# A change to a kernel

A Trainium2 kernel in Tile for eight cores. Each change is traced through the code before it is run; then its result is given, and at the end why.

## The inputs

From the reference program:

~~~python
kernel_name = 'mk_recurrent_d1_jaxref_r4_39b83b'
_drawn_inputs = setup_float32
def setup_float32(seed: int=0):
    np.random.seed(seed)
    _w = jnp.asarray
    def _L0_attn_setup():
        import jax, jax.numpy as jnp
        import numpy as np
        import math
        DIM = 256
        HEADS = 16
        HEAD_DIM = DIM // HEADS
        B, N = (1, 1024)
        key = jax.random.key(0)
        k1, k2, k3, k4 = jax.random.split(key, 4)
        content = jax.random.normal(k1, (B, N, DIM), dtype=jnp.float32)
        Wq = jnp.eye(DIM, dtype=jnp.float32) + 0.02 * jax.random.normal(k2, (DIM, DIM), dtype=jnp.float32)
        Wk = jnp.eye(DIM, dtype=jnp.float32) + 0.02 * jax.random.normal(k3, (DIM, DIM), dtype=jnp.float32)
        Wv = jnp.eye(DIM, dtype=jnp.float32) + 0.02 * jax.random.normal(k4, (DIM, DIM), dtype=jnp.float32)
        return {'content': content, 'Wq': Wq, 'Wk': Wk, 'Wv': Wv}
    _L0_attn_in = _L0_attn_setup()
    def _L0_ffn_setup():
        import jax, jax.numpy as jnp
        import numpy as np
        BLOCK = 16
        _GRID = jnp.array([0.0, 0.5, 1.0, 1.5, 2.0, 3.0, 4.0, 6.0], dtype=jnp.float32)
        _MID = jnp.array([0.25, 0.75, 1.25, 1.75, 2.5, 3.5, 5.0], dtype=jnp.float32)
        def fp4_quant_dequant(x):
            shape = x.shape
            xb = x.reshape(shape[:-1] + (shape[-1] // BLOCK, BLOCK))
            scale = jnp.max(jnp.abs(xb), axis=-1, keepdims=True) / 6.0
            scale = jnp.maximum(scale, jnp.float32(1e-12))
            xn = xb / scale
            idx = jnp.searchsorted(_MID, jnp.abs(xn))
            q = _GRID[idx] * jnp.sign(xn) * scale
            return q.reshape(shape)
        def fp4_linear(x, w):
            xq = fp4_quant_dequant(x)
            wq = fp4_quant_dequant(w)
            return jnp.einsum('bsk,nk->bsn', xq, wq)
        key = jax.random.key(0)
        k1, k2, k3, k4 = jax.random.split(key, 4)
        H, I = (256, 704)
        x = jax.random.normal(k1, (4, 1024, H), dtype=jnp.float32)
        w_gate = jax.random.normal(k2, (I, H), dtype=jnp.float32) * 0.02
        w_up = jax.random.normal(k3, (I, H), dtype=jnp.float32) * 0.02
        w_down = jax.random.normal(k4, (H, I), dtype=jnp.float32) * 0.02
        return {'x': x, 'w_gate': w_gate, 'w_up': w_up, 'w_down': w_down}
    _L0_ffn_in = _L0_ffn_setup()
    _d = {'L0_attn_content': _L0_attn_in['content'], 'L0_attn_Wq': _L0_attn_in['Wq'], 'L0_attn_Wk': _L0_attn_in['Wk'], 'L0_attn_Wv': _L0_attn_in['Wv'], 'L0_ffn_w_gate': _L0_ffn_in['w_gate'], 'L0_ffn_w_up': _L0_ffn_in['w_up'], 'L0_ffn_w_down': _L0_ffn_in['w_down']}
    _x0 = _d['L0_attn_content']
    _d['L0_attn_content'] = jax.random.normal(jax.random.fold_in(jax.random.key(0), 1), (4, 2048, 256), dtype=_x0.dtype)
    del _x0
    return _d
def setup_float32(seed=0):
    import zlib
    import numpy as np
    out = dict(_drawn_inputs(seed))
    spreads = {}
    factors = {'L0_attn_Wq': 8.0,
     'L0_attn_Wk': 8.0,
     'L0_attn_Wv': 8.0,
     'L0_ffn_w_gate': 8.0,
     'L0_ffn_w_up': 8.0,
     'L0_ffn_w_down': 8.0}
    for name, (base, spread) in spreads.items():
        noise = np.random.default_rng([zlib.crc32(name.encode()), seed]).standard_normal(out[name].shape)
        drawn = base * np.exp(spread * noise) if base else spread * noise
        out[name] = jnp.asarray(drawn.astype(out[name].dtype))
    for name, factor in factors.items():
        out[name] = (out[name] * factor).astype(out[name].dtype)
    return out
def setup_inputs():
    return {k: jnp.asarray(v).astype(jnp.bfloat16) for k, v in setup_float32(0).items()}
~~~

## The kernel

This version passes the check below. Parts that the changes do not touch are left out, as marked.

~~~python
from concourse import mybir
import concourse.bass as bass
dt = mybir.dt
A = mybir.AluOpType
AF = mybir.ActivationFunctionType
AX = mybir.AxisListType
EN = mybir.EngineType
BF, F16, F32, U32 = dt.bfloat16, dt.float16, dt.float32, dt.uint32
ALL = [list(range(8))]
SHIFT = 60.0
AUX = 16.0
NQ, NT = 5, 3
NB = 48
WS = 64.0
def input_shard_spec():
    return {
        "L0_attn_content": (("core_a", "core_b"), None, None),
        "L0_attn_Wq": (None, "hbm"),
        "L0_attn_Wk": (None, "hbm"),
        "L0_attn_Wv": (None, "hbm"),
        "L0_ffn_w_gate": ("hbm", None),
        "L0_ffn_w_up": ("hbm", None),
        "L0_ffn_w_down": (None, "hbm"),
    }
def kernel(tc, ins, outs):
# ... lines 26 to 28 left out
    V, S, T, G = nc.vector, nc.scalar, nc.tensor, nc.gpsimd
    xd = x[0, :, :].rearrange("(t p) f -> p t f", p=128)
    RW = (128, 128, 96)
# ... lines 32 to 40 left out
    ):
        xs = cp.tile([128, 16, 256], BF, name="xs", tag="E4")
        for c in range(4):
            (nc.sync, nc.scalar)[c % 2].dma_start(out=xs[:, 4 * c : 4 * c + 4, :], in_=xd[:, 4 * c : 4 * c + 4, :])
        wraw = cp.tile([128, 2, 3, 128], BF, name="wraw", tag="wq1")
        for i, n in enumerate(("L0_attn_Wk", "L0_attn_Wq", "L0_attn_Wv")):
            G.dma_start(out=wraw[:, :, i, :], in_=ins[n][:, :].rearrange("(k p) c -> p k c", p=128))
        wgr = cp.tile([128, 2, 3, 256], BF, name="wgr")
# ... lines 49 to 54 left out
        wdr = cp.tile([128, 2, 352], BF, name="wdr")
        nc.sync.dma_start(out=wdr[:, 0, :], in_=ins["L0_ffn_w_down"][bass.ds(j * 128, 128), :])
        nc.sync.dma_start(out=wdr[:, 1, :], in_=ins["L0_ffn_w_down"][bass.ds(128 - j * 128, 128), :])
        xres = cp.tile([128, 16, 128], BF, name="xres")
# ... lines 59 to 61 left out
        id16 = cp.tile([128, 128], F16, name="id16")
        idbf = cp.tile([128, 128], BF, name="idbf")
        idf = cp.tile([128, 128], F32, name="idf")
        tri = cp.tile([128, 128], BF, name="tri")
        eps = cp.tile([128, 1], F32, name="eps")
        wpad = cp.tile([128, 2, 2, 2, 4, 32], F16, name="wpad")
        wkv = cp.tile([128, 2, 2, 128], F16, name="wkv")
        va = cp.tile([128, 16, 8, 17], BF, name="va")
        mp = [cp.tile([128, 8, 4, 32], F16, name=f"mp{i}") for i in range(2)]
        ksp = cp.tile([128, 2, 4, 32], F16, name="ksp")
        blk = cp.tile([128, 4], BF, name="blk")
        hq = [cp.tile([128, 2, 384], BF, name=f"hq{i}") for i in range(NT)]
        kb = cp.tile([128, 1], F32, name="kb")
        V.memset(eps[:], 1e-5)
        G.memset(idf[:], 1.0)
        G.affine_select(out=idf[:], in_=idf[:], pattern=[[-1, 128]], base=0, channel_multiplier=1,
                        compare_op=A.is_equal, fill=0.0)
        V.memset(wpad[:], 0.0)
        idv = idf[:].rearrange("p (h r) -> p h r", h=4)
        dume = cp.tile([128, 1], F32, name="dume")
        xn = cp.tile([128, 16, 256], F16, name="xn", tag="E0")
        xnT = cp.tile([128, 2, 2048], F16, name="xnT", tag="E1")
        KT = cp.tile([128, 2, 2048], F16, name="KT")
        QT = cp.tile([128, 2, 2048], F16, name="QT")
        ktok = cp.tile([128, 16, 128], F16, name="ktok")
        k2 = cp.tile([128, 16, 64], F32, name="k2", tag="E2")
        st = cp.tile([128, 16, 6], F32, name="st")
        mv = cp.tile([128, 16, 2], F32, name="mv")
        sd = cp.tile([128, 16], F32, name="sd")
        rstd = cp.tile([128, 16], F32, name="rstd")
        nmr = cp.tile([128, 16], F32, name="nmr")
        nk = cp.tile([128, 16, 8], F32, name="nk")
        nmx = cp.tile([128, 4], F32, name="nmx")
        oh = cp.tile([128, 16, 4], F16, name="oh")
        kso = cp.tile([128, 16, 4, 16], F16, name="kso")
        ksT = cp.tile([128, 2, 128], F16, name="ksT")
        s16 = cp.tile([128, 16, 8, 16], BF, name="s16")
        gg = cp.tile([128, 16, 128], BF, name="gg")
        def stats(c):
            for t in range(4 * c, 4 * c + 4):
                V.bn_stats(out=st[:, t, :], in_=xs[:, t, :])
            for t in range(4 * c, 4 * c + 4):
                V.bn_aggr(out=mv[:, t, :], in_=st[:, t, :])
        def sqrt(c):
            cs = slice(4 * c, 4 * c + 4)
            S.activation(sd[:, cs], mv[:, cs, 1], AF.Sqrt, bias=eps[:], scale=1.0)
        def norm(c):
            cs = slice(4 * c, 4 * c + 4)
            V.reciprocal(rstd[:, cs], sd[:, cs])
            V.scalar_tensor_tensor(out=nmr[:, cs], in0=mv[:, cs, 0], scalar=-1.0, in1=rstd[:, cs], op0=A.mult, op1=A.mult)
            for u in range(4):
                t = 4 * c + u
                (V if u < (2 if c == 3 else 1) else G).tensor_scalar(out=xn[:, t, :], in0=xs[:, t, :], scalar1=rstd[:, t : t + 1],
                                                  scalar2=nmr[:, t : t + 1], op0=A.mult, op1=A.add)
        hp = {}
        def trans(c):
            p = hp["t", c] = pm.tile([128, 2, 512], F16, name="pt", tag=("mi", "acc")[c % 2])
            for u in range(4):
                for k in range(2):
                    T.transpose(p[:, k, 128 * u : 128 * u + 128], xn[:, 4 * c + u, 128 * k : 128 * k + 128], id16[:])
        def evac_x(c):
            S.copy(xnT[:, :, 512 * c : 512 * c + 512], hp["t", c][:])
        def proj_T(o, i, g, c):
            for k in range(2):
                T.matmul(o, lhsT=wpad[:, k, i, g, :, :].rearrange("p h r -> p (h r)"),
                         rhs=xnT[:, k, 512 * c : 512 * c + 512], start=(k == 0), stop=(k == 1))
        def proj_tok(o, i, c):
            for u in range(4):
                for k in range(2):
                    T.matmul(o[:, 128 * u : 128 * u + 128], lhsT=xnT[:, k, 512 * c + 128 * u : 512 * c + 128 * u + 128],
                             rhs=wkv[:, k, i, :], start=(k == 0), stop=(k == 1))
        def evac_K(o, g, c):
            S.activation(KT[:, g, 512 * c : 512 * c + 512], o, AF.Identity, bias=kb[:], scale=1.0)
        def evac_V(o, c):
            S.copy(va[:, 4 * c : 4 * c + 4, :, 0:16], o.rearrange("p (t h d) -> p t h d", t=4, d=16))
        def ktok_pe(c, o):
            hp["k", c] = o
            proj_tok(o, 0, c)
        def ktok_out(c):
            p = hp["k", c].rearrange("p (t f) -> p t f", t=4)
            S.activation(k2[:, 4 * c : 4 * c + 4, :], p[:, :, 0:64], AF.Square)
            S.copy(ktok[:, 4 * c : 4 * c + 4, :], p)
        def sel_norm(g, c):
            V.tensor_reduce(out=nk[:, 4 * c : 4 * c + 4, 4 * g : 4 * g + 4],
                            in_=k2[:, 4 * c : 4 * c + 4, :].rearrange("p t (h d) -> p t h d", d=16), op=A.add, axis=AX.X)
        def pick(g, E):
            nkg = nk[:, :, 4 * g : 4 * g + 4]
            V.tensor_reduce(out=nmx[:], in_=nkg.rearrange("p t h -> p h t"), op=A.max, axis=AX.X)
            V.tensor_tensor(out=oh[:], in0=nkg, in1=nmx[:].unsqueeze(1).to_broadcast([128, 16, 4]), op=A.is_ge)
            E.tensor_tensor(out=kso[:], in0=ktok[:, :, 64 * g : 64 * g + 64].rearrange("p t (h d) -> p t h d", d=16),
                            in1=oh[:].unsqueeze(3).to_broadcast([128, 16, 4, 16]), op=A.mult)
        def pick_sum(g, hs):
            with nc.allow_low_precision(reason="one key per row is selected: a sum of one non-zero term"):
                V.tensor_reduce(out=ksp[:, g, hs, 0:16], in_=kso[:, :, hs, :].rearrange("p t h d -> p h d t"), op=A.add, axis=AX.X)
        def sel_T(g, p):
            T.transpose(p, ksp[:, g, :, :].rearrange("p h r -> p (h r)"), id16[:])
        units = [(0, 0), (0, 1), (0, 2), (0, 3), (1, 0), (1, 1), (1, 2), (1, 3)]
        class StandIn:
            def __init__(self, ns, m):
                self.g, qt = units[ns[0]]
                self.n = n = 4 * len(ns)
                self.m = m
                self.mx = wp.tile([128, 4, n], F32, name="mx", tag="mx")
                self.sel = wp.tile([128, 4, n], F32, name="sel", tag="sel")
                self.pr = cp.tile([128, 128 * n], BF, name="pr", tag="pr")
                self.c0 = 512 * qt
                self.cs = slice(512 * qt, 512 * qt + 128 * n)
            def prod(self):
                V.tensor_tensor(out=self.pr[:], in0=QT[:, self.g, self.cs], in1=KT[:, self.g, self.cs], op=A.mult)
            def self_pe(self, p):
                for q0 in range(self.n):
                    T.matmul(p[:, q0, :], lhsT=self.pr[:, 128 * q0 : 128 * q0 + 128], rhs=blk[:], start=True, stop=True)
            def self_out(self, p):
                V.tensor_scalar(out=self.sel[:], in0=p.rearrange("p q h -> p h q"), scalar1=-1.0 / AUX, scalar2=None, op0=A.mult)
            def s1_pe(self, p, h, half):
                for q0 in range(4):
                    b = self.c0 + 512 * half + 128 * q0
                    T.matmul(p[:, q0, :], lhsT=QT[32 * h : 32 * h + 32, self.g, b : b + 128],
                             rhs=ksT[32 * h : 32 * h + 32, self.g, :], start=True, stop=True, tile_position=(32 * h, 0))
            def s1_max(self, p, h, half):
                V.tensor_reduce(out=self.mx[:, h, 4 * half : 4 * half + 4], in_=p, op=A.max, axis=AX.X)
            def small(self):
                m = self.m
                n = self.n
                V.scalar_tensor_tensor(out=self.mx[:], in0=self.mx[:], scalar=-1.0 / AUX, in1=self.sel[:], op0=A.mult, op1=A.min)
                mq = self.mx[:].rearrange("p h q -> p q h")
                V.tensor_scalar(out=self.mx[:], in0=self.mx[:], scalar1=-SHIFT / AUX, scalar2=-60000.0, op0=A.add, op1=A.max)
                V.tensor_copy(m[:, 0:n, :, 16], mq)
                V.tensor_tensor(out=m[:, 0:n, :, 17], in0=mq, in1=m[:, 0:n, :, 16], op=A.subtract)
            def mp_T(self, p):
                for q0 in range(self.n):
                    T.transpose(p[:, 128 * q0 : 128 * q0 + 128], self.m[:, q0, :, :].rearrange("p h r -> p (h r)"), id16[:])
            def add(self, p):
                o = QT[:, self.g, self.cs]
                V.tensor_tensor(out=o, in0=p, in1=o, op=A.add)
        si = StandIn([0], mp[0])
        def head():
            wr = lambda i, g: wraw[:, :, i, 64 * g : 64 * g + 64].rearrange("p k (h d) -> p k h d", d=16)
            def wcopy(g):
                for k in range(2):
                    S.copy(wpad[:, k, 0, g, :, 0:16], wr(0, g)[:, k])
                    S.activation(wpad[:, k, 1, g, :, 0:16], wr(1, g)[:, k], AF.Copy, scale=0.25)
            S.copy(id16[:], idf[:])
            stats(0)
            sqrt(0)
            S.copy(wkv[:, :, 0, :], wraw[:, :, 0, :])
            stats(1)
            V.tensor_reduce(out=kb[:], in_=idv[:, :, 16:20], op=A.add, axis=AX.XY)
            blkf = cp.tile([128, 4], F32, name="blkf")
            V.tensor_reduce(out=blkf[:], in_=idv[:, :, 0:16], op=A.add, axis=AX.X)
            norm(0)
            G.tensor_copy(blk[:], blkf[:])
            V.tensor_scalar(out=kb[:], in0=kb[:], scalar1=AUX, scalar2=None, op0=A.mult)
            trans(0)
            sqrt(1)
# ... lines 217 to 220 left out
            p = ps.tile([128, 3, 512], F32, name="pj", tag="sc")
            p2 = ps.tile([128, 3, 512], F32, name="pj", tag="sc")
# ... lines 223 to 236 left out
            ktok_pe(2, p[:, 2, :])
            proj_T(p2[:, 1, :], 0, 0, 0)
            evac_x(3)
            ktok_out(2)
            ktok_pe(3, p2[:, 0, :])
            ktok_out(3)
            proj_T(p2[:, 2, :], 1, 0, 0)
            S.copy(QT[:, 0, 0:512], p2[:, 2, :])
            evac_K(p2[:, 1, :], 0, 0)
            p = ps.tile([128, 3, 512], F32, name="pj", tag="sc")
            for c in range(1, 4):
                proj_T(p[:, c - 1, :], 0, 0, c)
            S.copy(wkv[:, :, 1, :], wraw[:, :, 2, :])
            S.activation(KT[:, 0, 512:2048], p[:].rearrange("p a f -> p (a f)"), AF.Identity, bias=kb[:], scale=1.0)
            for c in range(3):
# ... lines 252 to 255 left out
            sel_norm(0, 3)
            pick(0, V)
            pick_sum(0, slice(0, 4))
            si.prod()
            S.activation(dume[:], eps[:], AF.Exp)
            G.memset(va[:, :, :, 16:17], 1.0)
            pk = pm.tile([128, 128], F16, name="pks", tag="mi")
            sel_T(0, pk[:])
            V.tensor_copy(ksT[:, 0, :], pk[:])
            psf = pm.tile([128, 4, 4], F32, name="psf", tag="acc")
            si.self_pe(psf[:])
            si.self_out(psf[:])
            for h in range(2):
                p1 = pm.tile([128, 4, 128], F32, name="s1", tag=("mi", "acc")[h])
                si.s1_pe(p1[:], h, 0)
                si.s1_max(p1[:], h, 0)
            p1 = ps.tile([128, 2, 4, 128], F32, name="s1", tag="sc")
            for h in range(2, 4):
                si.s1_pe(p1[:, h - 2, :, :], h, 0)
            V.tensor_reduce(out=si.mx[:, 2:4, 0:4], in_=p1[:], op=A.max, axis=AX.X)
            wcopy(1)
            p2 = ps.tile([128, 3, 512], F32, name="pj", tag="sc")
            proj_T(p2[:, 2, :], 1, 0, 1)
            S.copy(QT[:, 0, 512:1024], p2[:, 2, :])
            for c in range(2):
                proj_tok(p2[:, c, :], 1, c)
            for c in range(2):
                evac_V(p2[:, c, :], c)
            si.small()
            pq = pm.tile([128, 512], F16, name="pmT", tag="mi")
            si.mp_T(pq[:])
            si.add(pq[:])
            G.tensor_copy(idbf[:], idf[:])
            G.memset(tri[:], 1.0)
            G.affine_select(out=tri[:], in_=tri[:], pattern=[[1, 128]], base=0, channel_multiplier=-1,
                            compare_op=A.is_ge, fill=0.0)
            for t_ in hq:
                G.memset(t_[:], 0.0)
        wgT = cp.tile([128, 2, 2, 352], F16, name="wgT")
        wdT = cp.tile([128, 3, 256], BF, name="wdT")
        xqT = cp.tile([128, 2, 2048], F16, name="xqT")
        left = {"q": NQ, "t": NT}
        def pool_lag(cost):
            state["pool"] = max(state["pool"], state["dve"]) + cost
            state["rt"] = state["pool"]
            return 0
        def take(q, t):
            while left["q"] < q or left["t"] < t:
                yield "D", 0, 1
            left["q"] -= q
            left["t"] -= t
        def quant(jobs, post, pool):
            js = []
            up = 1.0 + 2.0**-21
            tot = sum(jb[3] for jb in jobs) * 16
            for dst, src, P, nb, v in jobs:
                am = qp.tile([128, NB], F32, name="am", tag="am")[:, 0:nb]
                sc = qp.tile([128, NB], F32, name="qsc", tag="sc")[:, 0:nb]
                iv = qp.tile([128, NB], F32, name="qiv", tag="iv")[:, 0:nb]
                if v is None:
                    v = qp.tile([128, NB, 16], F32, name="qv", tag="qv")[:, 0:nb, :]
                m = qp.tile([128, NB, 16], F32, name="qm", tag="qm")[:, 0:nb, :]
                bc = lambda a, P=P, nb=nb: a[0:P, :].unsqueeze(2).to_broadcast([P, nb, 16])
                js.append((dst.rearrange("p (b e) -> p b e", e=16) if len(dst.shape) < 3 else dst.rearrange("p n (b e) -> p n b e", e=16), src.rearrange("p (b e) -> p b e", e=16), P, am, sc, iv, v, m, bc))
            N = len(js)
            for d, s3, P, am, sc, iv, v, m, bc in js:
                V.tensor_reduce(out=am[0:P, :], in_=s3, op=A.max, axis=AX.X, apply_absolute_value=True)
            yield "D", 1.1 * tot + 60 * N, 0
            for d, s3, P, am, sc, iv, v, m, bc in js:
                V.tensor_scalar(out=iv[0:P, :], in0=am[0:P, :], scalar1=up / 6.0, scalar2=up * 1e-12, op0=A.mult, op1=A.max)
                V.tensor_scalar(out=sc[0:P, :], in0=am[0:P, :], scalar1=-post / 6.0, scalar2=-post * 1e-12, op0=A.mult, op1=A.min)
            yield "D", 190 * N, 0
            for d, s3, P, am, sc, iv, v, m, bc in js:
                V.reciprocal(iv[0:P, :], iv[0:P, :])
                G.tensor_tensor(out=v[0:P], in0=s3, in1=bc(iv), op=A.mult)
            yield "D", 350 * N, pool_lag(2.1 * tot)
            for d, s3, P, am, sc, iv, v, m, bc in js:
                V.tensor_scalar(out=m[0:P].bitcast(U32), in0=v[0:P].bitcast(U32), scalar1=0x7F800000, scalar2=0x00400000,
                                op0=A.bitwise_and, op1=A.bitwise_or)
            yield "D", 0.55 * tot + 60 * N, 0
            for d, s3, P, am, sc, iv, v, m, bc in js:
                V.tensor_scalar(out=m[0:P], in0=m[0:P], scalar1=1.5, scalar2=2.0**22, op0=A.max, op1=A.mult)
            yield "D", 0.55 * tot + 60 * N, 0
            for k, (d, s3, P, am, sc, iv, v, m, bc) in enumerate(js):
                E = G if pool else V
# ... lines 341 to 353 left out
        def mi(shape, dtype, name):
            return pm.tile(shape, dtype, name=name, tag="mi")
        lock = set()
        done = set()
        def g_gate_up(i):
            wq = cp.tile([128, 3, 256], F16, name="wq", tag=f"wq{i}")
# ... lines 360 to 370 left out
        def g_down():
            wq2 = cp.tile([128, 2, 352], BF, name="wq2", tag="wq0")
# ... lines 373 to 383 left out
        def g_xq(c):
            xq = wp.tile([128, 4, 256], F16, name="xq", tag="xq")
            yield from take(2, 0)
            jobs = []
            for u in range(2):
                x32 = qp.tile([128, NB, 16], F32, name="x32", tag="qv")[:, 0:32, :]
# ... lines 390 to 405 left out
        def g_tok(t2):
# ... lines 407 to 411 left out
            th = qp.tile([128, NB, 16], F32, name="th", tag="qv")[:, 0:44, :]
            gt = tp.tile([128, 2, 352], F32, name="gt", tag="gt")
# ... lines 414 to 445 left out
            hT = wp.tile([128, 2, 3, 128], BF, name="hT", tag="hT")
            V.tensor_copy(hT[:], p[:])
            if c not in yo:
                yo[c] = wp.tile([128, 4, 128], F32, name="yo", tag="yo")
                yp[c] = wp.tile([128, 4, 128], BF, name="yp", tag="yp")
# ... lines 451 to 463 left out
        def g_y(c):
# ... lines 465 to 469 left out
            ye = cp.tile([128, 8, 512], BF, name="ye", tag=f"E{c % 2}")
# ... lines 471 to 477 left out
            ys = wp.tile([128, 512], F32, name="ys", tag="ys")
# ... lines 479 to 482 left out
            ty = cp.tile([128, 512], F32, name="ty", tag="ty")
# ... lines 484 to 489 left out
        def g_proj():
            def one(i, g, c):
                p = mi([128, 512], F32, "pj2")
                proj_T(p[:], i, g, c)
                return p
            for c in range(2, 4):
                if c > 2:
                    yield "P", 870, 0
                p = one(1, 0, c)
                yield "E", 600, 1
                V.tensor_copy(QT[:, 0, 512 * c : 512 * c + 512], p[:])
                done.add(f"q{c}")
                yield "P", 870, 0
                p = mi([128, 512], F32, "pj2")
                proj_tok(p[:], 1, c)
                yield "E", 600, 1
                V.tensor_copy(va[:, 4 * c : 4 * c + 4, :, 0:16], p[:].rearrange("p (t h d) -> p t h d", t=4, d=16))
                done.add(f"v{c}")
        def g_proj1():
            def one(i, g, c):
                p = mi([128, 512], F32, "pj2")
                proj_T(p[:], i, g, c)
                return p
            for c in range(4):
                yield "P", 870, 0
                p = one(0, 1, c)
                yield "E", 600, 1
                V.tensor_scalar(out=KT[:, 1, 512 * c : 512 * c + 512], in0=p[:], scalar1=kb[:], scalar2=None, op0=A.add)
            for c in range(4):
                yield "P", 870, 0
                p = one(1, 1, c)
                yield "E", 600, 1
                V.tensor_copy(QT[:, 1, 512 * c : 512 * c + 512], p[:])
            done.add("proj")
        def g_sel1():
            for c in range(4):
# ... lines 526 to 541 left out
            V.tensor_copy(ksT[:, 1, :], p[:])
            done.add("sel")
        def g_standin(k):
            s = StandIn(groups[k], mp[k % 2])
            n = s.n
            yield "D", 0, 0
            s.prod()
            yield "D", 135 * n + 60, 0
            yield "P", 27 * n, 2
            p = mi([128, n, 4], F32, "psf")
            s.self_pe(p[:])
            yield "E", 80, 1
            s.self_out(p[:])
            for _ in range(n):
                h, half = yield "Q", 0, 0
                p = mi([128, 4, 128], F32, "s1")
                s.s1_pe(p[:], h, half)
                yield "F", 600, 0
                s.s1_max(p[:], h, half)
            yield "D", 0, 1
            s.small()
            yield "D", 300, 0
            yield "P", 108 * n, 2
            p = mi([128, 128 * n], F16, "pmT")
            s.mp_T(p[:])
            yield "E", 70 * n + 60, 1
            s.add(p[:])
            done.update(f"s{u}" for u in groups[k])
        dall = cp.tile([128, 8, 16], F32, name="dall")
        flags = cp.tile([128, 2], F32, name="flags")
        def check_range(us, o):
            d = dall[:, us, :].rearrange("p u f -> p (u f)")
            n = 16 * (us.stop - us.start)
            cl = cp.tile([128, n], F32, name="cl", tag=f"cl{n}")
            V.tensor_scalar(out=cl[:], in0=d, scalar1=1e-30, scalar2=1e34, op0=A.max, op1=A.min)
            V.tensor_tensor(out=cl[:], in0=cl[:], in1=d, op=A.not_equal)
            V.tensor_reduce(out=o, in_=cl[:], op=A.max, axis=AX.X)
        pieces = [[0, 4], [1, 5], [3], [2, 6], [7]]
        unit_done = set()
        hold = {}
        def store(e, qt, g0, W):
            for b in range(4):
                for jj in range(2):
                    c0 = 128 * jj + 64 * g0
                    nc.sync.dma_start(
                        out=out[b, 512 * qt : 512 * qt + 512, c0 : c0 + W].rearrange("(q p) c -> p q c", p=128),
                        in_=e[:, 2 * b + jj, 0 : 4 * W].rearrange("p (q c) -> p q c", q=4))
        def g_emit(ps_):
            g0, qt = units[ps_[0]]
            W = 64 * len(ps_)
            sl = slice(4 * qt, 4 * qt + 4)
            cs = slice(64 * g0, 64 * g0 + W)
            last = ps_ == pieces[-1]
            X = 2 if last else 0
            o = cp.tile([128, 4 * W + X], BF, name="o16", tag=f"o{ps_[0]}")
            e = cp.tile([128, 8, 4 * W + X], BF, name="ev", tag=("E2", "E3", "ev3", "E4", "ev4")[pieces.index(ps_)])
            o3 = o[:, 0 : 4 * W].rearrange("p (q c) -> p q c", q=4)
            V.tensor_tensor(out=o3, in0=s16[:, sl, :, :].rearrange("p q h d -> p q (h d)")[:, :, cs], in1=gg[:, sl, cs], op=A.mult)
            if last:
                check_range(slice(7, 8), flags[:, 1:2])
                V.tensor_copy(o[:, 4 * W : 4 * W + 2], flags[:])
# ... lines 603 to 605 left out
            yield "D", 600, 0
            while lock:
                yield "D", 0, 1
            lock.add(1)
# ... lines 610 to 618 left out
        def order(qt):
            zone = list(range(4 * qt, 4 * qt + 4))
            rest = [k for k in range(16) if k not in zone]
            return rest[:4] + zone + rest[4:]
        items = [(u, kb_, h) for u in range(8) for kb_ in order(units[u][1]) for h in range(4)]
        tiles = [items[i : i + 3] for i in range(0, len(items), 3)]
        accs, masks, touched = {}, {}, set()
        def make_masks(i, pt, only=None):
            for n, (u, kb_, h) in enumerate(tiles[i]):
                if only is not None and u != only:
                    continue
                z = kb_ - 4 * units[u][1]
                if 0 <= z <= 3:
                    md = mdp.tile([128, 128], BF, name="md", tag="md")
                    V.tensor_tensor(out=md[:], in0=pt[:, n, 128 * z : 128 * z + 128], in1=tri[:], op=A.mult)
                    masks[u, kb_, h] = md
                    state["dve"] += 137
        def av(u, kb_, h, P):
            g, qt = units[u]
            hh = 4 * g + h
            if u not in accs:
                accs[u] = pm.tile([128, 4, 4, 17], F32, name="acc", tag="acc")
            acc = accs[u]
            od = order(qt)
            for q0 in range(4):
                z = kb_ - 4 * qt - q0
                st_ = u not in touched
                touched.add(u)
                last = kb_ == od[-1] and h == 3 and q0 == 3
                lhs = P[:, 128 * q0 : 128 * q0 + 128]
                if z < 0:
                    T.matmul(acc[:, q0, h, :], lhsT=lhs, rhs=va[:, kb_, hh, :], start=st_, stop=last, skip_group_check=True)
                else:
                    T.matmul(acc[:, q0, h, 16:17], lhsT=lhs, rhs=va[:, kb_, hh, 16:17], start=st_, stop=last, skip_group_check=True)
                if z == 0:
                    T.matmul(acc[:, q0, h, 0:16], lhsT=masks[u, kb_, h][:], rhs=va[:, kb_, hh, 0:16], start=False, stop=False,
                             skip_group_check=True)
            return kb_ == od[-1] and h == 3
        def finish_unit(u):
            g, qt = units[u]
            acc = accs[u]
            D = dall[:, u, :].rearrange("p (q h) -> p q h", h=4)
            V.tensor_copy(D, acc[:, :, :, 16])
            rd = wp.tile([128, 4, 4], F32, name="rd", tag="rd")
            V.reciprocal(rd[:], D)
            V.tensor_tensor(out=s16[:, 4 * qt : 4 * qt + 4, 4 * g : 4 * g + 4, :], in0=acc[:, :, :, 0:16],
                            in1=rd[:].unsqueeze(3).to_broadcast([128, 4, 4, 16]), op=A.mult)
            unit_done.add(u)
            if u == 6:
                check_range(slice(0, 7), flags[:, 0:1])
        class Task:
            def __init__(self, gen, start=0, bank=False):
                self.gen, self.kind, self.cost, self.ready, self.bank = gen, "D", 0, start, bank
                self.rt = 0.0
        tasks = []
        state = {"bank": None, "dve": 0.0, "pe": 0.0, "act": 0.0, "pool": 3000.0, "free": 0.0, "bank_pe": 0.0, "q": False, "rt": 0.0}
        exp_end = {-1: 0.0, -2: 0.0}
        EXP = 1340.0
        TOL = 150.0
        DT = 1150.0
        def resume(tk, i, arg=None):
            try:
                kind, cost, lag = tk.gen.send(arg) if arg is not None else next(tk.gen)
            except StopIteration:
                if state["bank"] is tk:
                    state["bank"] = None
                tasks.remove(tk)
                tk.kind = ""
                return
            if kind in "DPQ" and state["bank"] is tk:
                state["bank"] = None
                state["free"] = state["dve"]
            if kind == "D":
                state["dve"] += cost
            tk.rt = max(state["rt"], state["dve"] if kind in "PR" else 0.0)
            state["rt"] = 0.0
            tk.kind, tk.cost, tk.ready = kind, cost, i + lag
        def dve_turn(i, kinds, budget):
            again = True
            while again:
                again = False
                for tk in list(tasks):
                    if tk.kind in kinds and tk.ready <= i and (tk.kind != "D" or state["dve"] < budget and tk.rt <= state["dve"] + 100):
                        if tk.kind in "EF":
                            state["dve"] = max(state["dve"], state["bank_pe"]) + tk.cost
                        if tk.kind == "A":
                            state["act"] += 600
                        resume(tk, i)
                        again = tk.kind == "D" and tk.cost > 0 or again
        def fits(tk, i):
            return max(state["pe"], state["free"], tk.rt) + tk.cost + 563 <= max(state["act"], exp_end[i]) + TOL
        def use_pe(tk):
            state["pe"] = max(state["pe"], state["free"], tk.rt) + tk.cost
            state["bank_pe"] = state["pe"]
        def free_heads(i):
            return set(range(4)) - {h for _, _, h in tiles[i]} if i < n_t else set(range(4))
        def pe_turn(i):
            tk = state["bank"]
            if tk is not None:
                if tk.kind == "R" and tk.ready <= i and fits(tk, i):
                    use_pe(tk)
                    resume(tk, i)
                return
            q = next((tk for tk in tasks if tk.kind == "Q" and tk.ready <= i + 1), None)
            p = next((tk for tk in [proj] + tasks if tk.kind == "P" and tk.ready <= i and fits(tk, i)), None)
            if q and p is not proj and state["free"] < max(state["act"], exp_end[i]) and (not p or not state["q"] or q.due - i < 2 * len(s1_left[id(q)]) + 12):
                state["bank"] = q
                state["q"] = True
            elif p:
                state["bank"] = p
                use_pe(p)
                state["q"] = False
                resume(p, i)
        def row_turn(i):
            tk = state["bank"]
            if tk is not None and tk.kind == "Q":
                h = min(s1_left[id(tk)], key=lambda a: (a[0] not in free_heads(i), a))
                s1_left[id(tk)].remove(h)
                state["pe"] = max(state["pe"], state["free"]) + 190
                state["bank_pe"] = state["pe"]
                resume(tk, i, h)
        proj = Task(g_proj())
        proj.kind, proj.cost = "P", 870
        tasks.append(proj)
        started = {0}
        groups = [[0], [1], [2, 3], [4, 5], [6, 7]]
        queue = [g_gate_up(0), g_gate_up(1), g_xq(0), g_proj1(), g_down(), g_sel1()]
        for t in range(8):
            if t % 2 == 0 and t // 2 < 3:
                queue.append(g_xq(t // 2 + 1))
            queue.append(g_tok(t))
# ... lines 750 to 752 left out
        emitted = 0
        pend = []
        n_t = len(tiles)
        fin_q = []
        ptiles = {}
        need_first = [min(i for i, it in enumerate(tiles) if any(a[0] == u for a in it)) for u in range(8)]
        s1_left = {}
        with tc.manual_schedule(engines={EN.PE, EN.Activation, EN.DVE, EN.Pool}):
            head()
            i = 0
            while True:
                live = i < n_t
                if not live:
                    exp_end[i] = exp_end[i - 1] + EXP
                base = exp_end[i - 2]
                state["pe"] = max(state["pe"], base)
                state["dve"] = max(state["dve"], base - 500)
                if live:
                    for k in range(1, len(groups)):
                        g, q = units[groups[k][0]][0], units[groups[k][-1]][1]
                        if k not in started and need_first[groups[k][0]] - (22 if len(groups[k]) < 2 else 42) <= i and ({"proj", "sel"} <= done if g else q < 2 or f"q{q}" in done):
                            started.add(k)
                            tk = Task(g_standin(k), i)
                            tk.due = need_first[groups[k][0]]
                            s1_left[id(tk)] = {(h, f) for h in range(4) for f in range(len(groups[k]))}
                            tasks.insert(0, tk)
                    sc = ps.tile([128, len(tiles[i]), 512], F32, name="sct", tag="sc")
                    for m, (u, kb_, h) in enumerate(tiles[i]):
                        g, qt = units[u]
                        assert u == 0 or f"s{u}" in done, (u, i)
                        T.matmul(sc[:, m, :], lhsT=KT[32 * h : 32 * h + 32, g, 128 * kb_ : 128 * kb_ + 128],
                                 rhs=QT[32 * h : 32 * h + 32, g, 512 * qt : 512 * qt + 512], start=True, stop=True,
                                 tile_position=(32 * h, 0))
                    pt = ppool.tile([128, len(tiles[i]), 512], BF, name="P", tag="P")
                    state["pe"] += 563
                    state["act"] = exp_end[i] = max(state["act"], state["pe"]) + EXP
                row_turn(i)
                if live:
                    pend.append((i, pt))
                    ptiles[i] = pt
                for u, i0 in fin_q:
                    if u not in unit_done:
                        finish_unit(u)
                        state["pe"] = state["dve"] = max(state["dve"], av_end) + 900
                while pend and (pend[0][0] <= i - 4):
                    ii, pp_ = pend[0]
                    stop = False
                    its = list(enumerate(tiles[ii]))
                    for n, (u, kb_, h) in its:
                        if (ii, n) in touched:
                            continue
                        if u not in accs and u > 0 and u - 1 not in unit_done:
                            stop = True
                            break
                        touched.add((ii, n))
                        assert kb_ < 8 or f"v{kb_ // 4}" in done
                        if av(u, kb_, h, pp_[:, n, :]):
                            fin_q.append((u, i))
                    if stop:
                        break
                    pend.pop(0)
                    state["pe"] += 327
                av_end = state["pe"]
                if live:
                    S.activation(pt[:], sc[:], AF.Exp)
                if state["bank_pe"] <= max(state["dve"], base - 200):
                    dve_turn(i, "E", 0)
                if i - 2 in ptiles:
                    state["dve"] = max(state["dve"], base)
                    make_masks(i - 2, ptiles.pop(i - 2))
                if state["bank"] is not None and state["bank"].kind in "EF" and state["bank"].ready <= i:
                    dve_turn(i, "D", state["bank_pe"] - 150)
                    dve_turn(i, "EF", 0)
                while len(ffn_tasks) < 8 and queue:
                    tk = Task(queue.pop(0), i)
                    ffn_tasks.append(tk)
                    tasks.append(tk)
                ffn_tasks = [t for t in ffn_tasks if t in tasks]
                dve_turn(i, "D", base + (DT if not fin_q or fin_q[-1][1] < i else 700))
                pe_turn(i)
                dve_turn(i, "A", 0)
                ffn_tasks = [t for t in ffn_tasks if t in tasks]
                if emitted < len(pieces) and f"g{units[pieces[emitted][0]][1]}" in done and set(pieces[emitted]) <= unit_done:
                    tasks.insert(0, Task(g_emit(pieces[emitted]), i))
                    emitted += 1
                i += 1
                if not live and not pend and not tasks and not queue and emitted == len(pieces):
                    break
                assert i < 1000
        e = hold["e"]
        fr = cp.tile([128, 1], BF, name="fr")
        V.tensor_reduce(out=fr[:], in_=e[:, :, e.shape[2] - 2 :], op=A.max, axis=AX.XY)
        pf = pm.tile([1, 1], F32, name="pf", tag="mi")
        T.matmul(pf[:], lhsT=fr[:], rhs=va[:, 0, 0, 16:17], start=True, stop=True)
        fi = cp.tile([1, 1], dt.int32, name="fi")
        V.tensor_copy(fi[:], pf[:])
        unsafe = nc.values_load(fi[0:1, 0:1], min_val=0, max_val=1024)
        def recompute(u):
            g, qt = units[u]
            rt = cp.tile([128, 4, 4, 2], F32, name="rt", tag="rt")
            rm = cp.tile([128, 4, 4], F32, name="rm", tag="rm")
            m = mp[0]
            G.memset(m[:], 0.0)
            for h in range(4):
                for q0 in range(4):
                    b = 512 * qt + 128 * q0
                    for f in range(2):
                        p = ps.tile([128, 2, 512], F32, name="sf", tag="sc")
                        for k in range(2):
                            c = 1024 * f + 512 * k
                            T.matmul(p[:, k, :], lhsT=QT[32 * h : 32 * h + 32, g, b : b + 128],
                                     rhs=KT[32 * h : 32 * h + 32, g, c : c + 512], start=True, stop=True, tile_position=(32 * h, 0))
                        V.tensor_reduce(out=rt[:, h, q0, f : f + 1], in_=p[:], op=A.max, axis=AX.XY)
            V.tensor_reduce(out=rm[:], in_=rt[:], op=A.max, axis=AX.X)
            V.tensor_scalar(out=rm[:], in0=rm[:], scalar1=-1.0 / AUX, scalar2=None, op0=A.mult)
            rq = rm[:].rearrange("p h q -> p q h")
            V.tensor_copy(m[:, 0:4, :, 18], rq)
            V.tensor_tensor(out=m[:, 0:4, :, 19], in0=rq, in1=m[:, 0:4, :, 18], op=A.subtract)
            p = pm.tile([128, 512], F16, name="pmT", tag="mi")
            for q0 in range(4):
                T.transpose(p[:, 128 * q0 : 128 * q0 + 128], m[:, q0, :, :].rearrange("p h r -> p (h r)"), id16[:])
            o = QT[:, g, 512 * qt : 512 * qt + 512]
            V.tensor_tensor(out=o, in0=p[:], in1=o, op=A.add)
            for i in range(n_t):
                its = [(n, it) for n, it in enumerate(tiles[i]) if it[0] == u]
                if not its:
                    continue
                sc = ps.tile([128, 3, 512], F32, name="sct", tag="sc")
                pt = ppool.tile([128, 3, 512], BF, name="P", tag="P")
# ... lines 882 to 891 left out
        with tc.If(unsafe > 0):
# ... lines 893 to 896 left out
            for ps_ in pieces:
                g0, qt = units[ps_[0]]
                W = 64 * len(ps_)
                sl = slice(4 * qt, 4 * qt + 4)
                cs = slice(64 * g0, 64 * g0 + W)
                o = cp.tile([128, 4, W], BF, name="of", tag="o0")
                e = cp.tile([128, 8, 4 * W], BF, name="ef", tag="E2")
# ... lines 904 to 911 left out
~~~

## The check

Each version is built for the chip and then run in the instruction-level simulator with its race detector on. The run must end, and the outputs must be finite and agree with the reference within bounds. A version can fail by a data race, a semaphore race, a deadlock, NaN or inf, wrong values, a read of memory that it has not written, or a refusal by the build. The simulator fills memory that was never written with NaN and refuses most reads of bytes that still belong to an earlier tile. Tile gives a tile its slot at its first write; tiles of one tag take their slots in the order in which the code first writes them, while other ready work may be reordered; a deadlock over slots is found when the kernel is built.

## Change 1, to the kernel above

~~~diff
--- before.py
+++ after.py
@@ -67,6 +67,7 @@
         wpad = cp.tile([128, 2, 2, 2, 4, 32], F16, name="wpad")
         wkv = cp.tile([128, 2, 2, 128], F16, name="wkv")
         va = cp.tile([128, 16, 8, 17], BF, name="va")
+        vz = cp.tile([128, 17], BF, name="vz")
         mp = [cp.tile([128, 8, 4, 32], F16, name=f"mp{i}") for i in range(2)]
         ksp = cp.tile([128, 2, 4, 32], F16, name="ksp")
         blk = cp.tile([128, 4], BF, name="blk")
@@ -259,6 +260,8 @@
             si.prod()
             S.activation(dume[:], eps[:], AF.Exp)
             G.memset(va[:, :, :, 16:17], 1.0)
+            G.memset(vz[:], 0.0)
+            G.memset(vz[:, 16:17], 1.0)
             pk = pm.tile([128, 128], F16, name="pks", tag="mi")
             sel_T(0, pk[:])
             V.tensor_copy(ksT[:, 0, :], pk[:])
@@ -276,9 +279,9 @@
             wcopy(1)
             p2 = ps.tile([128, 3, 512], F32, name="pj", tag="sc")
             proj_T(p2[:, 2, :], 1, 0, 1)
-            S.copy(QT[:, 0, 512:1024], p2[:, 2, :])
             for c in range(2):
                 proj_tok(p2[:, c, :], 1, c)
+            S.copy(QT[:, 0, 512:1024], p2[:, 2, :])
             for c in range(2):
                 evac_V(p2[:, c, :], c)
             si.small()
@@ -649,7 +652,7 @@
                 if z < 0:
                     T.matmul(acc[:, q0, h, :], lhsT=lhs, rhs=va[:, kb_, hh, :], start=st_, stop=last, skip_group_check=True)
                 else:
-                    T.matmul(acc[:, q0, h, 16:17], lhsT=lhs, rhs=va[:, kb_, hh, 16:17], start=st_, stop=last, skip_group_check=True)
+                    T.matmul(acc[:, q0, h, :], lhsT=lhs, rhs=vz[:], start=st_, stop=last, skip_group_check=True)
                 if z == 0:
                     T.matmul(acc[:, q0, h, 0:16], lhsT=masks[u, kb_, h][:], rhs=va[:, kb_, hh, 0:16], start=False, stop=False,
                              skip_group_check=True)
@@ -671,10 +674,13 @@
                 self.gen, self.kind, self.cost, self.ready, self.bank = gen, "D", 0, start, bank
                 self.rt = 0.0
         tasks = []
-        state = {"bank": None, "dve": 0.0, "pe": 0.0, "act": 0.0, "pool": 3000.0, "free": 0.0, "bank_pe": 0.0, "q": False, "rt": 0.0}
+        state = {"bank": None, "dve": 0.0, "pe": 0.0, "act": 0.0, "pool": 3000.0, "free": 0.0, "bank_pe": 0.0, "q": False, "rt": 0.0, "cols": 0.0}
+        WARM = 0.65
+        BUSY = 1300
         exp_end = {-1: 0.0, -2: 0.0}
-        EXP = 1340.0
-        TOL = 150.0
+        EXP = 1331.0
+        LAT = 180.0
+        TOL = 300.0
         DT = 1150.0
         def resume(tk, i, arg=None):
             try:
@@ -700,16 +706,28 @@
                 for tk in list(tasks):
                     if tk.kind in kinds and tk.ready <= i and (tk.kind != "D" or state["dve"] < budget and tk.rt <= state["dve"] + 100):
                         if tk.kind in "EF":
-                            state["dve"] = max(state["dve"], state["bank_pe"]) + tk.cost
+                            state["dve"] = max(state["dve"], state["bank_pe"] + LAT) + tk.cost
                         if tk.kind == "A":
                             state["act"] += 600
                         resume(tk, i)
                         again = tk.kind == "D" and tk.cost > 0 or again
         def fits(tk, i):
-            return max(state["pe"], state["free"], tk.rt) + tk.cost + 563 <= max(state["act"], exp_end[i]) + TOL
+            end = max(state["pe"], state["free"] + LAT, tk.rt + LAT) + WARM * tk.cost
+            return end + 370 + LAT <= max(state["act"], exp_end[i]) + TOL
         def use_pe(tk):
-            state["pe"] = max(state["pe"], state["free"], tk.rt) + tk.cost
+            state["pe"] = max(state["pe"], state["free"] + LAT, tk.rt + LAT) + WARM * tk.cost
+            state["cols"] += 1.18 * tk.cost
             state["bank_pe"] = state["pe"]
+        def keep_warm(sc):
+            n = int(BUSY - state["cols"])
+            state["cols"] = 384 + 204
+            w = wpad[:, 0, :, :, :, :].rearrange("p a b h r -> p (a b h r)")
+            while n > 0:
+                T.matmul(sc[:, 0, 0 : min(n, 512)], lhsT=w[:, 0:128], rhs=w[:, 0 : min(n, 512)], start=True, stop=True)
+                state["pe"] += min(n, 512) / 1.95
+                n -= 512
+        def diag(i):
+            return sum(0 <= kb_ - 4 * units[u][1] <= 3 for u, kb_, _ in tiles[i]) if 0 <= i < n_t else 0
         def free_heads(i):
             return set(range(4)) - {h for _, _, h in tiles[i]} if i < n_t else set(range(4))
         def pe_turn(i):
@@ -734,7 +752,8 @@
             if tk is not None and tk.kind == "Q":
                 h = min(s1_left[id(tk)], key=lambda a: (a[0] not in free_heads(i), a))
                 s1_left[id(tk)].remove(h)
-                state["pe"] = max(state["pe"], state["free"]) + 190
+                state["pe"] = max(state["pe"], state["free"] + LAT) + 150
+                state["cols"] += 128
                 state["bank_pe"] = state["pe"]
                 resume(tk, i, h)
         proj = Task(g_proj())
@@ -765,7 +784,7 @@
                 if not live:
                     exp_end[i] = exp_end[i - 1] + EXP
                 base = exp_end[i - 2]
-                state["pe"] = max(state["pe"], base)
+                state["pe"] = max(state["pe"], base + 65)
                 state["dve"] = max(state["dve"], base - 500)
                 if live:
                     for k in range(1, len(groups)):
@@ -777,6 +796,7 @@
                             s1_left[id(tk)] = {(h, f) for h in range(4) for f in range(len(groups[k]))}
                             tasks.insert(0, tk)
                     sc = ps.tile([128, len(tiles[i]), 512], F32, name="sct", tag="sc")
+                    keep_warm(sc)
                     for m, (u, kb_, h) in enumerate(tiles[i]):
                         g, qt = units[u]
                         assert u == 0 or f"s{u}" in done, (u, i)
@@ -784,17 +804,20 @@
                                  rhs=QT[32 * h : 32 * h + 32, g, 512 * qt : 512 * qt + 512], start=True, stop=True,
                                  tile_position=(32 * h, 0))
                     pt = ppool.tile([128, len(tiles[i]), 512], BF, name="P", tag="P")
-                    state["pe"] += 563
-                    state["act"] = exp_end[i] = max(state["act"], state["pe"]) + EXP
+                    state["pe"] += 370
+                    state["act"] = exp_end[i] = max(state["act"], state["pe"] + LAT) + EXP
                 row_turn(i)
                 if live:
                     pend.append((i, pt))
                     ptiles[i] = pt
+                fin = False
                 for u, i0 in fin_q:
                     if u not in unit_done:
                         finish_unit(u)
-                        state["pe"] = state["dve"] = max(state["dve"], av_end) + 900
-                while pend and (pend[0][0] <= i - 4):
+                        fin = True
+                        state["dve"] = max(state["dve"], av_end + LAT) + 800
+                first = 400
+                while pend and pend[0][0] <= i - 4 and not fin:
                     ii, pp_ = pend[0]
                     stop = False
                     its = list(enumerate(tiles[ii]))
@@ -811,17 +834,18 @@
                     if stop:
                         break
                     pend.pop(0)
-                    state["pe"] += 327
+                    state["pe"] += first + 27 * diag(ii)
+                    first = 324
                 av_end = state["pe"]
                 if live:
                     S.activation(pt[:], sc[:], AF.Exp)
-                if state["bank_pe"] <= max(state["dve"], base - 200):
+                if state["bank_pe"] + LAT <= max(state["dve"], base):
                     dve_turn(i, "E", 0)
                 if i - 2 in ptiles:
-                    state["dve"] = max(state["dve"], base)
+                    state["dve"] = max(state["dve"], base + 95)
                     make_masks(i - 2, ptiles.pop(i - 2))
                 if state["bank"] is not None and state["bank"].kind in "EF" and state["bank"].ready <= i:
-                    dve_turn(i, "D", state["bank_pe"] - 150)
+                    dve_turn(i, "D", state["bank_pe"])
                     dve_turn(i, "EF", 0)
                 while len(ffn_tasks) < 8 and queue:
                     tk = Task(queue.pop(0), i)
~~~

### Trace

1. Hunks in order.
- New tile `vz` [128,17] BF in `cp`.
- Two Pool memsets fill `vz`: 0.0 everywhere, then 1.0 in column 16.
- In `head`, the ScalarE copy of `p2[:, 2, :]` to `QT[:, 0, 512:1024]` moves behind two `proj_tok` calls on `p2` banks 0 and 1.
- In `av`, the z >= 0 matmul writes 17 columns from `vz` instead of column 16 from `va`.
- Cost constants, `fits`, `use_pe`, `LAT` and `cols` change the build-time schedule model.
- `keep_warm(sc)` adds matmuls into `sc[:, 0, :]`. `diag(i)` is a count only.
- In the main loop, a turn that calls `finish_unit` now skips the `av` loop. The E and D conditions and cost numbers shift.

2. `vz`. `G.memset(vz[:], 0.0)` and `G.memset(vz[:, 16:17], 1.0)` overlap in column 16. Can the zero land last? Both write the same tile, and the tile dependency orders the second behind the first, so the later 1.0 stays. The first reader is `av`, in the loop after `head()`, and the tile dependency orders PE behind Pool. Growth is 34 bytes per partition before padding; the total cannot be formed because `cp` and other allocations are partly hidden. Growth is small.

3. The moved copy. `proj_T(p2[:, 2, :], 1, 0, 1)` writes bank 2, and the `proj_tok` calls write banks 0 and 1. The copy reads bank 2 later, and nothing rewrites that bank meanwhile. The next writer of its "sc" slot waits for the release of `p2`. `QT[:, 0, 512:1024]` is first needed by unit 1's stand-in in the loop, later than `head`. The order on ScalarE is now copy, then the two `evac_V`. No operand changed owner.

4. `av`, values. For z >= 0, `acc[:, q0, h, :]` gains P.T @ [0,...,0,1]: 0 in columns 0:16 and the row sum in 16. Unit 0, qt=0: `order(0)` is 4..7, 0..3, 8..15. The first matmul is kb=4, q0=0, h=0, z=4, start=True, clearing the bits of the bank. acc is 4*4*17*4 = 1088 bytes, one bank. Then q0=1..3 (z=3,2,1) with start False find clear bits and overwrite with 0 and the sum. At kb=0, q0=0, z=0: `vz` adds 0, then the masked matmul adds into 0:16, whose bits are set to a value of 0. The sum is right. At kb=0, q0=1, z=-1, the full `va` row is added.
Unit 3, qt=3: order 0..3, 12..15, 4..11. Kb 0 starts with z=-12, a full write; later `vz` adds 0. The last matmul is kb=11, h=3, q0=3, z=-4. Correct too.

5. Can 0 times P give NaN? Only if P is inf or NaN. The exponent is shifted down by SHIFT=60 below the stand-in, and `check_range` flags denominators above 1e34. An overflow of P would need a score about 148 above the stand-in. The same P columns already fed the denominator, so an inf would already have appeared on the way in the passing version. Operands are BF on both sides, [128,128] and [128,17]: legal.

6. `keep_warm` shapes. `wpad` is [128,2,2,2,4,32]; indexing dimension 1 leaves p,a,b,h,r with 2*2*4*32 = 512 elements. lhsT is 128 columns, rhs up to 512, both F16, output up to 512 fp32 in one bank. First call: cols=0, n=1300, so 512, 512 and 276. Then cols becomes 588; with no task, n=712, so 512 and 200. With `use_pe` of 870, cols = 588+1026 = 1614, n is negative and there is no matmul. n=1 would still be a legal width. The source is fully written: `V.memset(wpad[:], 0.0)`, then `wcopy` in `head`. No NaN source.

7. Is the garbage in `sc[:, 0, :]` harmful? The score matmul for m=0 writes all 512 columns with start=True, stop=True, so it overwrites. `S.activation(pt[:], sc[:], AF.Exp)` reads after that. The slot wait moves to the first warm matmul, the first write of `sc`, and waits for exp(i-2) if two slots exist. The pair is a full 128-row matmul followed by a 32-row tile at (32h, 0) in one bank. Could the two overlap and collide? The Trainium skill's PSUM page describes the collision as between different row tiles of one tiling mode. Here the first matmul occupies all four row groups, including the one the score matmul needs, so the two are not disjoint row tiles. The TensorE page gives matmul start and completion in program order. The later scores m=1 and m=2 go to other banks. No conflict follows from this, though it is a new adjacency.

8. Skipped `av` turn. Say unit u's last item sits in tile ii, processed at turn i=ii+4. Unit 0 has 64 items; tile 21 holds item 63 and then items 64, 65 of unit 1. At turn 25 item 63 runs, then `u not in accs and u - 1 not in unit_done` stops. Turn 26 calls `finish_unit(0)` and now skips. Turn 27 runs the rest of tile 21, then tiles 22 and 23. At the activation of turn 26 the unread P tiles are 21..26, six instead of four.
Does this form a slot cycle? With B slots, exp(k) waits on av(k-B). Tile 21 frees at turn 27, after the PE scores of turn 27, which need exp(25). If B=4, exp(25) would need tile 21 and the cycle closes. If B=5, exp(26) needs tile 21, while scores(27) need only exp(25): no cycle. The size of `ppool` is in the left-out lines 32 to 40, so no fault can be read off.

9. Masks under the backlog. Masks are made for tile i-2 and zone items are numbers 16..31 of a unit, about five tiles past the boundary. The backlog at a boundary covers the first nine or so items, so the `md` count does not grow. After turn 27 `pend` is back to its usual depth.

10. acc reuse. `finish_unit(u)` reads on VectorE and is traced before the next unit's start matmul, so there is a wait as before. At the end, unit 7 finishes on a turn where `pend` is already empty, so the skip leaves nothing behind. The loop still ends.

11. Schedule model. An assertion might trip: `f"s{u}" in done` or `f"v{kb_ // 4}" in done`. Typical turn: pe = base+65, +365 warm, +370, then +324..400 of av gives about base+1200. `fits` for cost 870 adds 565+550, about base+2315, against exp_end[i]+300 = base+2962. It fits, so projections advance at least as readily. Stand-ins are inserted first, 22 or 42 turns ahead, with four or eight rows to do. VectorE budgets move by about 100 to 200 ns. All names (`LAT`, `fin`, `first`, `av_end`, `WARM`) are set before use: `fin_q` is empty on turn 0, so `av_end` is not read early.

12. Does the new interleaving break slots of hidden tasks (`g_tok`, `g_y`, `quant`)? `take` and `lock` guard them, and the "mi" bank is still owned through `state["bank"]`. Their bodies are left out and are not guessed.

13. Weighing. Arithmetic, accumulation bits and operands close. The riskiest new access is the warm write to `sc[:, 0, :]` before row-tiled scores, closed by the start=True full overwrite in program order. The remaining doubt is the P-slot backlog with an unseen buffer count. A pass is forecast.

Verdict before the run: it passes the check (chance of passing: 82 in 100).

### Result

The version deadlocked.

~~~text
concourse.bass_interp.DeadlockException: Deadlock detected!
Tile pr_553 (needed by I-585, InstTensorTensor from kernel.py::171) is waiting for a slot of tag 'pr' (without tag= or offset=, a tile's tag is its name) of pool 'const' (bufs=1); all of that tag's slots are held by pr_460.
Tile psf_587 (needed by I-588, InstMatmult from kernel.py::174) is waiting for a slot of tag 'mi' of pool 'pm' (bufs=1); all of that tag's slots are held by pj2_558.
If the tiles on a line above must be live at the same time, raise bufs= for their tag or give some of them another tag.
Core 0, ins I-586, InstTensorCopy from kernel.py::509 deadlocked waiting for instruction I-585, InstTensorTensor from kernel.py::171 to start in instruction I-586
Core 0, ins I-589, InstMatmult from kernel.py::174 deadlocked waiting for instruction I-588, InstMatmult from kernel.py::174 to start in instruction I-589
Core 0, ins I-590, InstMatmult from kernel.py::174 deadlocked waiting for instruction I-589, InstMatmult from kernel.py::174 to start in instruction I-590
Core 0, ins I-593, InstMatmult from kernel.py::726 deadlocked waiting for instruction I-591, InstMatmult from kernel.py::174 to start in instruction I-593
Core 0, ins I-594, InstMatmult from kernel.py::726 deadlocked waiting for instruction I-593, InstMatmult from kernel.py::726 to start in instruction I-594
Core 0, ins I-595, InstMatmult from kernel.py::803 deadlocked waiting for instruction I-594, InstMatmult from kernels/ti
~~~

## Trying a fix

Tag `pr` has one slot. I-585 is `prod` of group [2, 3]; it waits for pr_460, group [1]'s product. The readers of pr_460 are the four `self_pe` matmuls I-588 to I-591, whose psf_587 waits for `mi`, held by pj2_558. Its reader, the `va` copy I-586, stands behind I-585 on VectorE: a cycle. The message is cut after I-595. `pe_turn` takes `proj` before any stand-in. The new `fits`, `use_pe` and `TOL` likely let every projection fit in turn, so `q3` joined `done` and group [2, 3] started before group [1] had its `self_pe`. A repair must trace each `prod` after the previous group's `self_pe`. A guard in `g_standin` does so for every later group and leaves the cost model alone; a second slot would spend unseen space.

~~~diff
--- before.py
+++ after.py
@@ -549,4 +549,6 @@
             n = s.n
             yield "D", 0, 0
+            while k > 1 and f"pr{k - 1}" not in done:
+                yield "D", 0, 1
             s.prod()
             yield "D", 135 * n + 60, 0
@@ -554,4 +556,5 @@
             p = mi([128, n, 4], F32, "psf")
             s.self_pe(p[:])
+            done.add(f"pr{k}")
             yield "E", 80, 1
             s.self_out(p[:])
~~~

The `va` copy is now traced without a blocked `prod` ahead of it, so pj2_558 frees `mi`, `self_pe` runs and `pr` is released. Group [2, 3] loses a few turns out of about forty, so its `s2` assertion should hold. The larger risk is a fault that this one hid: six unread P tiles at a unit boundary deadlock if the unseen `ppool` has four slots. That keeps the forecast moderate. Chance of passing: 66 in 100.

The patched version passed the check.

The run confirms that ordering each `prod` behind the previous group's `self_pe` clears the deadlock; the patched version was not run on a chip. The patch cures the fault. "A repair must trace each `prod` after" is too strong: issuing the `va` copy before the `prod` would also break this cycle. That the retuned costs let every projection fit stays a guess, resting partly on left-out task costs. The P-slot fear did not materialise.

## Why change 1 failed

A one-slot tag must not be rewritten, in queue order, ahead of whatever frees it, including the work that frees its last reader's own slot. The rule comes from the message and the code under `tc.manual_schedule`. The old kernel has the same tag and the same start test. Nothing printed in it enforces the order: only the order that its modelled costs gave kept the two groups apart.

On a chip. The build stops while the instructions are being ordered, so no program exists and nothing reaches a chip.

The trace in hindsight. Step 12 drew too much from a true clause, "the "mi" bank is still owned through `state["bank"]`". That flag says who holds the bank; it does not keep another task's VectorE work from being queued before the evacuating copy.

Step 11 saw that projections "advance at least as readily" and that stand-ins are "inserted first", yet missed that `[proj] + tasks` ranks `proj` above them for `P`. No step visited `tag="pr"`, a single slot shared by stand-ins whose starting windows both open by turn 0. Listing group 1 waiting for `P` while group 2 becomes eligible at `q3` would have shown the possible cycle. Step 13 was therefore wrong to call the P-slot backlog the remaining doubt.

Which of the changed costs moved the order was not tested alone. Step 8's worry about P slots is not what the message reports, and the patched version passed with the skipped `av` turn still in place.

To carry over. When a change retunes the costs that order hand-scheduled tasks, list each one-slot tag shared by two live tasks and check that the first task's last reader, and whatever frees that reader's own slot, is not queued behind the second task's write. A flag owning one resource does not order the others.
